# A change to a kernel

A Trainium2 kernel in raw Bass. Each change is traced through the code before it is run; then its result is given, and at the end why.

## The inputs

From the reference program:

~~~python
kernel_name = 'mk_gnn_resnorm_d4_gnn_r64_f63da3'
~~~

The reference program's inputs, by name, type and shape:

~~~text
x: float32 [50000, 128]
src: int32 [25000]
dst: int32 [25000]
edge_attr_64: float32 [25000, 64]
edge_weight: float32 [25000]
L0_gnn_W0: float32 [128, 128]
L0_gnn_b0: float32 [128]
L0_gnn_We: float32 [3, 64, 128]
L0_gnn_be: float32 [3, 128]
L0_gnn_Wg: float32 [3, 128, 512]
L0_gnn_att_src: float32 [3, 4, 128]
L0_gnn_att_dst: float32 [3, 4, 128]
L0_gnn_bg: float32 [3, 128]
L0_gnn_gamma: float32 [3, 128]
L0_gnn_beta: float32 [3, 128]
L1_gnn_W1: float32 [128, 128]
L1_gnn_b1: float32 [128]
L1_gnn_W2: float32 [128, 128]
L1_gnn_b2: float32 [128]
L2_gnn_W: float32 [128, 128]
L2_gnn_b: float32 [128]
L3_gnn_W1: float32 [256, 128]
L3_gnn_b1: float32 [128]
L3_gnn_W2: float32 [256, 128]
L3_gnn_b2: float32 [128]
~~~

## The kernel

This version passes the check below. Parts that the changes do not touch are left out, as marked.

~~~python
from contextlib import ExitStack
import concourse.bass as bass
from concourse import mybir
F32 = mybir.dt.float32
I32 = mybir.dt.int32
ALU = mybir.AluOpType
ACT = mybir.ActivationFunctionType
AX = mybir.AxisListType
P = 128
D = 128
DE = 64
HEADS = 4
# ... lines 13 to 17 left out
ROW = 256
QUAD = P // GB
STEP = QUAD // HEADS
KEY, COEF, SELF, ALPHA = 2, 3, 6, 8
def sizes(n_nodes, n_edges):
    nb = max(-(-n_edges // (P * GB)), -(-(n_nodes + 1) // (2 * P * GB)))
# ... lines 24 to 37 left out
def skewed(eng, total, lag, step, span=2):
    lo = (lag + 1 + span) // 2 * 2
    hi = lo + max(total - lo, 0) // span * span
    def fixed(n):
        step(lambda behind: Batch(0, n - behind, span) if 0 <= n - behind < total else None)
    for n in range(min(lo, total + lag)):
        fixed(n)
    if hi > lo:
        with eng.Fori(0, (hi - lo) // span, 1) as i:
            for u in range(span):
                step(lambda behind: Batch(i, lo + u - behind, span))
    for n in range(hi, total + lag):
        fixed(n)
# ... lines 51 to 53 left out
class Chain:
    def __init__(self, eng, sem, per_turn=0):
        self.eng, self.sem, self.n, self.per_turn, self.turn = eng, sem, 0, per_turn, None
    def begin(self, turn):
        assert self.turn is None or self.n == self.per_turn, (self.n, self.per_turn)
        self.turn, self.n = turn, 0
    def step(self, ins):
        self.n += 1
        ins.then_inc(self.sem, 1)
        self.eng.wait_ge(self.sem, self.turn.count(self.per_turn, self.n) if self.turn else self.n)
# ... lines 64 to 87 left out
    def __init__(self, slots, nodes, rows=None):
        self.slots, self.nodes, self.rows = slots, nodes, rows
def program(nc, io, n_nodes, n_edges):
    nb, n_slots, n_rows_nodes = sizes(n_nodes, n_edges)
    n_tiles = nb * GB
# ... lines 93 to 95 left out
    with ctx:
        def sb(name, shape, dt=F32):
            return ctx.enter_context(nc.sbuf_tensor(name, shape, dt))
# ... lines 99 to 117 left out
        meta = sb("meta", [P, n_tiles, 12])
# ... lines 119 to 149 left out
        node_map = sb("node_map", [P, 2, n_tiles, 4])
        src_map, dst_map = node_map[:, 0, :, :], node_map[:, 1, :, :]
# ... lines 152 to 235 left out
        def edge_structure():
            with ExitStack() as c, Semaphores(nc) as sem:
                def s(name, shape, dt=F32):
                    return c.enter_context(nc.sbuf_tensor(name, shape, dt))
# ... lines 240 to 259 left out
                with nc.Block() as block:
# ... lines 261 to 325 left out
                    def _(dve):
# ... lines 327 to 393 left out
                        st(nc.vector.tensor_copy(parts(meta[:, :, 1]), bank[6][:, 2 * rq:4 * rq].rearrange("p (j q) -> p j q", j=2)))
                        st(nc.vector.memset(val[:, 1, :], 1.0))
                        st(nc.vector.tensor_tensor(val[:, 2, :], tst[:, :], row_no[:, :], ALU.mult))
                        st(nc.vector.tensor_scalar(tail_bound[:, :], tst[:, :], 0.5, 2.0 * FAR, ALU.subtract, ALU.mult))
# ... lines 398 to 402 left out
                        for k in range(2):
                            st(nc.vector.tensor_scalar(parts(dst_map[:, :, 1 + k]),
                                                       bank[2][:, 2 * k * rq:(2 * k + 2) * rq].rearrange("p (j q) -> p j q", j=2),
                                                       1.0, None, ALU.add))
                        st(nc.vector.memset(dst_map[:, :, 3], 1.0))
# ... lines 408 to 412 left out
        def layer_weights(w_first, b_first, beta_col, bias):
            with ExitStack() as c, Semaphores(nc) as sem:
                def s(name, shape, dt=F32):
                    return c.enter_context(nc.sbuf_tensor(name, shape, dt))
# ... lines 417 to 425 left out
                with nc.Block() as block:
# ... lines 427 to 457 left out
                    def _(dve):
                        st = Chain(dve, chain).step
# ... lines 460 to 476 left out
                        st(nc.vector.tensor_tensor(flat_w, flat_w, head_av[:, :].unsqueeze(2).to_broadcast([P, 3 * HEADS, D]),
                                                   ALU.subtract))
# ... lines 479 to 487 left out
                        for l in range(3):
                            st(nc.vector.scalar_tensor_tensor(bias[:, l, 0, :], bias[:, l, 0, :], bias_av[:, l:l + 1], fold[:, l, :],
                                                              ALU.subtract, ALU.subtract))
# ... lines 491 to 495 left out
        def node_chain(w_first, b_first, beta_col, bias):
            n_batches = 2 * nb
            with ExitStack() as c, Semaphores(nc) as sem:
                def s(name, shape, dt=F32):
                    return c.enter_context(nc.sbuf_tensor(name, shape, dt))
# ... lines 501 to 521 left out
                placed, fetched = (ctx.enter_context(nc.semaphore(f"map_{what}")) for what in ("placed", "fetched"))
                b_x, b_rows, b_y, b_t = bank[0], bank[1], bank[2:5], [None, bank[5], bank[6]]
                def node_rows(l, b):
                    return batch_rows(tables[l].nodes, b.batch())
                def flat(t):
                    return t[:, :, :].rearrange("p g d -> p (g d)")
                with nc.Block() as block:
                    @block.sync
                    def _(sp):
# ... lines 531 to 566 left out
                        skewed(sp, n_batches, 12, step, 4)
# ... lines 568 to 573 left out
                    def _(pool):
                        skip = nc.gpsimd.to_reg(n_rows_nodes - 1)
                        def place(t):
                            nc.gpsimd.indirect_dma_start(
                                out=row_map, out_offset=bass.IndirectOffsetOnAxis(ap=slot_node[:, t:t + 1], axis=0),
                                in_=dst_map[:, t, :], in_offset=None, bounds_check=skip, oob_is_err=False).then_inc(placed, 16)
                        def fetch(t):
                            nc.gpsimd.indirect_dma_start(
                                out=src_map[:, t, :], out_offset=None, in_=row_map,
# ... lines 583 to 589 left out
                        def map_step(t):
                            for u in (t, t + 1):
                                if u < n_tiles:
                                    place(u)
                                else:
                                    fetch(u - n_tiles)
                        for n in range(n_batches + 7):
                            if 7 <= n:
                                add_rows(1, n - 7)
                            if n < n_batches:
                                hold(pool, first_made, n - 2)
                                if n == nb:
                                    pool.wait_ge(placed, 16 * n_tiles)
# ... lines 603 to 607 left out
                        pool.wait_ge(fetched, 16 * n_tiles)
                    @block.tensor
                    def _(pe):
# ... lines 611 to 658 left out
                        skewed(pe, n_batches, 7, step, 4)
                    @block.scalar
                    def _(act):
# ... lines 662 to 720 left out
                        skewed(act, n_batches, 10, step, 4)
                    @block.vector
                    def _(dve):
                        def beta_k(l):
                            return beta_w[:, l:l + 1, :].to_broadcast([P, GB, D])
                        def invert(l, b):
                            r = b.half
                            dve.wait_ge(dev_made[l], b.count(1, 1))
                            nc.vector.reciprocal(dev[l][r][:, :], dev[l][r][:, :]).then_inc(inverse[l], 1)
# ... lines 730 to 780 left out
                        def last_invert(b):
                            r = b.half
                            dve.wait_ge(z_dev, b.count(1, 1))
                            nc.vector.reciprocal(dev[3][r][:, :], dev[3][r][:, :]).then_inc(z_inverse, 1)
# ... lines 785 to 835 left out
                        skewed(dve, n_batches, 10, step, 4)
        def first_slots(w_first, b_first, beta_col):
            with ExitStack() as c, Semaphores(nc) as sem:
                def pairs(name, shape=(P, GB * P)):
                    return [c.enter_context(nc.sbuf_tensor(f"{name}{r}", list(shape), F32)) for r in range(2)]
                def fours(name):
                    return [c.enter_context(nc.sbuf_tensor(f"{name}{r}", [P, GB * P], F32)) for r in range(4)]
                xt, hidden = pairs("slot_xt"), pairs("slot_hidden")
                ht, rows, pick, pick_t = (fours(n) for n in ("slot_ht", "slot_rows", "slot_pick", "slot_pick_t"))
                x = [c.enter_context(nc.sbuf_tensor(f"slot_x{r}", [P, GB, D], F32)) for r in range(4)]
                gathered = [ctx.enter_context(nc.semaphore(f"gathered_raw{r}")) for r in range(4)]
                now_key = pairs("now_key", (P, GB))
                scores = [c.enter_context(nc.sbuf_tensor(f"slot_scores{r}", [P, P], F32)) for r in range(4)]
                ea = [c.enter_context(nc.sbuf_tensor(f"slot_ea{r}", [DE, GB * P], F32)) for r in range(4)]
# ... lines 850 to 859 left out
                with nc.Block() as block:
                    @block.sync
                    def _(sp):
                        sp.dma_start(tail_list, dst_row[P - 1:P, :]).then_inc(tails_in, 16)
                        sp.wait_ge(tails_in, 16)
                        for k in range(n_tails):
                            n = min(P, n_tiles - k * P)
# ... lines 867 to 900 left out
                        skewed(sp, nb, 4, step, 4)
# ... lines 902 to 918 left out
                    def _(pe):
# ... lines 920 to 966 left out
                        skewed(pe, nb, 2, step, 64)
                    @block.scalar
                    def _(act):
# ... lines 970 to 994 left out
                        skewed(act, nb, 2, step, 4)
                    @block.vector
                    def _(dve):
                        def step(at):
                            b = at(0)
                            if b:
                                r = b.half
                                t = bass.ds(b.batch() * GB, GB)
                                nc.vector.tensor_copy(now_key[r][:, :], meta[:, t, KEY]).then_inc(key_read, 1)
# ... lines 1004 to 1020 left out
                        skewed(dve, nb, 2, step, 4)
        def edge_scores(l, first, second, t_in, t_mid, t_out, start, end, solo=False):
            n_part, patch = end - start, l and not start
            with ExitStack() as c, Semaphores(nc) as sem:
                def s(name, shape, dt=F32):
                    return c.enter_context(nc.sbuf_tensor(f"{name}_s{l + 3 * solo}", shape, dt))
# ... lines 1027 to 1042 left out
                gathered = [ctx.enter_context(nc.semaphore(f"gathered{l + 3 * solo}_{r}")) for r in range(4)]
                tails_in = ctx.enter_context(nc.semaphore(f"tails_in{l + 3 * solo}"))
# ... lines 1045 to 1067 left out
                with nc.Block() as block:
                    @block.sync
                    def _(sp):
# ... lines 1071 to 1075 left out
                        def load_rows(b, h):
# ... lines 1077 to 1079 left out
                            sp.dma_start(flat(x[h][b.slot]), batch_rows(t_in.nodes, 2 * start + b.twin(h).batch())).then_inc(x_in[h][b.slot], 16)
# ... lines 1081 to 1088 left out
                        def store_middle(b, h):
# ... lines 1090 to 1092 left out
                            sp.dma_start(batch_rows(t_mid.nodes, 2 * start + b.twin(h).batch()), flat(mid[h][b.slot])).then_inc(mid_stored[h][b.slot], 16)
                        def store_rows(b, h):
# ... lines 1095 to 1097 left out
                            sp.dma_start(batch_rows(t_out.nodes, 2 * start + b.twin(h).batch()), flat(z[h][b.slot])).then_inc(z_stored[h][b.slot], 16)
# ... lines 1099 to 1162 left out
                        skewed(sp, n_part, 6 if solo else 5, step_solo if solo else step_two if first else step_one, 4)
# ... lines 1164 to 1171 left out
                    def _(pool):
# ... lines 1173 to 1195 left out
                        if l == 0:
                            nc.gpsimd.tensor_copy(src_row[:, :], src_map[:, :, 0]).then_inc(rows_known, 1)
                            pool.wait_ge(rows_known, 1)
                        if patch:
                            for k in range(n_tails):
                                n = min(P, n_tiles - k * P)
# ... lines 1202 to 1215 left out
                    def _(pe):
# ... lines 1217 to 1342 left out
                        skewed(pe, n_part, 3 if solo else 1 if first else 3, step_solo if solo else step_two if first else step_one, 4)
                    @block.scalar
                    def _(act):
# ... lines 1346 to 1454 left out
                        skewed(act, n_part, 3 if solo else 2, step_solo if solo else step_two if first else step_one, 4)
                    @block.vector
                    def _(dve):
# ... lines 1458 to 1462 left out
                        def difference(b):
# ... lines 1464 to 1467 left out
                            nc.vector.tensor_tensor(flat(delta[r]), flat(src_got[b.slot]), b_spread[:, :],
                                                    ALU.subtract).then_inc(delta_made, 1)
                        def middle(b, h):
# ... lines 1471 to 1491 left out
                        def scale(b, h):
                            n = nth(b, h)
                            dve.wait_ge(z_dev, n.count(1, 1))
                            nc.vector.reciprocal(dev[side(b, h)][:, :], dev[side(b, h)][:, :]).then_inc(z_inverse, 1)
# ... lines 1496 to 1498 left out
                        def step_two(at):
# ... lines 1500 to 1509 left out
                            if b:
                                residual(b, 1)
                                scale(b, 0)
                                middle(b, 1)
                                moments(b, 1)
                            b = at(0)
                            if b:
# ... lines 1517 to 1519 left out
                                middle(b, 0)
# ... lines 1521 to 1541 left out
                        def step_solo(at):
# ... lines 1543 to 1546 left out
                            if b:
                                residual(b, 0)
                                middle(b, 0)
# ... lines 1550 to 1554 left out
                        skewed(dve, n_part, 3 if solo else 2, step_solo if solo else step_two if first else step_one, 4)
        def softmax(layer):
            with ExitStack() as c, Semaphores(nc) as sem:
                lr, sr = (c.enter_context(nc.sbuf_tensor(f"{n}_{layer}", [rq, HEADS, ROW], F32)) for n in ("edge_r", "self_r"))
                inverse = c.enter_context(nc.sbuf_tensor(f"inverse_{layer}", [P, 2, 4 * rq], F32))
                shift = c.enter_context(nc.sbuf_tensor(f"self_shift_{layer}", [P, HEADS], F32))
                ends_made, turned, chain, edge_in, self_in, edge_ready, shift_made, self_spread, self_ready, less_max, edge_exp, self_exp = (
# ... lines 1562 to 1574 stand in the diff
                with nc.Block() as block:
                    @block.sync
                    def _(sp):
# ... lines 1578 to 1582 left out
                    def _(pool):
                        if layer == 0:
                            pool.wait_ge(ew_out, 1)
                        pool.wait_ge(edge_in, 32)
# ... lines 1587 to 1605 stand in the diff
                                st(nc.gpsimd.tensor_tensor(meta[:, :, SELF + k], dst_map[:, :, 1 + k], dst_map[:, :, 1 + k], ALU.mult))
                            st(nc.gpsimd.tensor_tensor(coef[0], coef[0], w_part[:, :], ALU.mult))
                    @block.scalar
                    def _(act):
                        if layer == 0:
                            act.wait_ge(ew_turned, 1)
                            for k in range(3):
                                ins = nc.scalar.copy(ew_rows[:, k, :], bank[4 + k][0:rq, 0:ROW])
                            ins.then_inc(ew_out, 1)
# ... lines 1615 to 1617 left out
                            ins = nc.scalar.activation(sr[:, h, :], seg_f[:, h, :], ACT.Identity, bias=shift[0:rq, h:h + 1])
                        ins.then_inc(self_ready, 1)
                        act.wait_ge(less_max, 1)
# ... lines 1621 to 1626 stand in the diff
                            pe.wait_ge(ew_ready, 2)
                            nc.tensor.matmul(bank[7][:, 0:3], ones[:, :], ew_sum[:, 0:3], start=True, stop=True)
                            for k in range(3):
# ... lines 1630 to 1632 left out
                            ins.then_inc(ew_turned, 1)
# ... lines 1634 to 1649 left out
                    def _(dve):
                        ch = Chain(dve, chain)
                        st = ch.step
                        if layer == 0:
                            nc.vector.tensor_reduce(ew_sum[:, 0:3], ew[:, :, :], AX.X, ALU.add).then_inc(ew_ready, 1)
                            dve.wait_ge(ew_ready, 1)
                            for k in range(3):
                                ins = nc.vector.tensor_scalar(ew[:, k, :], ew[:, k, :], be1[:, k:k + 1], None, ALU.add)
                            ins.then_inc(ew_ready, 1)
# ... lines 1659 to 1664 stand in the diff
                        dve.wait_ge(self_in, 32)
                        st(nc.vector.tensor_tensor(sr[:, :, :], sr[:, :, :], tail_bound[:, :].unsqueeze(1).to_broadcast([rq, HEADS, ROW]),
                                                   ALU.min))
# ... lines 1668 to 1670 left out
                        for h in range(HEADS):
                            c_h = att_shift[0:rq, layer, h:h + 1]
                            ins = nc.vector.scalar_tensor_tensor(lr[:, h, :], seg_f[:, h, :], c_h, lr[:, h, :], ALU.subtract, ALU.add)
# ... lines 1674 to 1679 left out
                        nc.vector.tensor_tensor(lr[:, :, :], lr[:, :, :], seg_f[:, :, :], ALU.subtract).then_inc(less_max, 1)
                        nc.vector.tensor_tensor(sr[:, :, :], sr[:, :, :], seg_f[:, :, :], ALU.subtract).then_inc(less_max, 1)
# ... lines 1682 to 1687 left out
                        for k in range(2):
                            dve.wait_ge(sum_turned, k + 1)
                            st(nc.vector.reciprocal(inverse[:, k, :], bank[4 + k][:, 0:4 * rq]))
                            for h in (2 * k, 2 * k + 1):
                                o = (h % 2) * 2 * rq
                                st(nc.vector.tensor_tensor(meta[:, :, ALPHA + h].rearrange("p (q j) -> p j q", j=2),
                                                           bank[2 + k][:, o:o + 2 * rq].rearrange("p (j q) -> p j q", j=2),
                                                           inverse[:, k, o:o + 2 * rq].rearrange("p (j q) -> p j q", j=2), ALU.mult))
        def carry(dve, b, sems, tails, flags, carried, sums, dve_pace):
# ... lines 1697 to 1704 left out
            nc.vector.tensor_tensor(carried[r][:, :, :], flags[:, :, 0:2], t[:, 0:GB].unsqueeze(2).to_broadcast([P, GB, 2]),
# ... lines 1706 to 1708 left out
        def attend(l):
            last = l == 2
            with ExitStack() as c, Semaphores(nc) as sem:
                def s(name, shape, dt=F32):
                    return c.enter_context(nc.sbuf_tensor(f"{name}_m{l}", shape, dt))
# ... lines 1714 to 1718 left out
                part, half_sum, agg = (pairs(n) for n in ("part", "half_sum", "agg"))
# ... lines 1720 to 1743 left out
                with nc.Block() as block:
                    @block.sync
                    def _(sp):
# ... lines 1747 to 1812 left out
                        skewed(sp, nb, 6 if last else 7, step_last if last else step, 4)
# ... lines 1814 to 1822 left out
                    def _(pool):
                        def step(at):
                            b = at(0)
                            if b:
                                r = b.half
                                pool.wait_ge(m_made, b.count(4, 4))
                                nc.gpsimd.tensor_tensor(flat(part[r]), flat(part[r]), flat(half_sum[r]), ALU.add).then_inc(parts_added, 1)
# ... lines 1830 to 1835 left out
                        if last:
                            for b in range(nb):
# ... lines 1838 to 1842 left out
                                nc.gpsimd.tensor_tensor(flat(part[r]), flat(part[r]), flat(half_sum[r]), ALU.add).then_inc(parts_added, 1)
                                raw_rows(b, (2, 3))
                        else:
                            skewed(pool, nb, 0, step, 4)
                    @block.tensor
                    def _(pe):
# ... lines 1849 to 1854 left out
                        def sum_edges(b):
# ... lines 1856 to 1859 left out
                            for k in range(GB):
                                ins = nc.tensor.matmul(b_sum[r][:, k * P:(k + 1) * P], part[r][:, k, :], pick[b.slot][:, k, :],
# ... lines 1862 to 1932 left out
                        skewed(pe, nb, 2 if last else 5, step_last if last else step, 4)
                    @block.scalar
                    def _(act):
                        nc.scalar.activation(warm[:, :], eps[:, :], ACT.Sqrt)
                        def weigh(b, k):
                            r = b.half
                            if k == 0:
                                hold(act, carry_added, b.count(1, -1))
                                nc.scalar.copy(now[r][:, :, :], meta[:, bass.ds(b.batch() * GB, GB), :]).then_inc(now_read, 1)
# ... lines 1942 to 1944 left out
                            nc.scalar.activation(part[r][:, k, :], b_h[k % n_h][:, 0:D], ACT.Copy, scale=now[r][:, k, ALPHA:ALPHA + 1])
# ... lines 1946 to 2030 left out
                        skewed(act, nb, 3 if last else 5, step_last if last else step, 4)
                    @block.vector
                    def _(dve):
                        nc.vector.memset(tails[1][:, :], 0.0).then_inc(tails_zero, 1)
                        dve.wait_ge(tails_zero, 1)
                        def combine_heads(b, k):
# ... lines 2037 to 2039 left out
                            for to, j in ((part[r][:, k, :], 2), (half_sum[r][:, k, :], 3)):
# ... lines 2041 to 2043 left out
                        def layer_norm(b):
# ... lines 2045 to 2047 left out
                            nc.vector.reciprocal(dev[r][:, :], dev[r][:, :]).then_inc(inverse, 1)
# ... lines 2049 to 2063 left out
                        def finish(b):
# ... lines 2065 to 2071 left out
                            else:
                                nc.vector.scalar_tensor_tensor(to[:, :, :], to[:, :, :], 0.0,
                                                               beta_w[:, l + 1:l + 2, :].to_broadcast([P, GB, D]), ALU.max,
# ... lines 2075 to 2086 left out
                        def scale(b):
                            r = b.half
                            dve.wait_ge(z_dev_made, b.count(1, 1))
                            nc.vector.reciprocal(z_dev[r][:, :], z_dev[r][:, :]).then_inc(z_inverse, 1)
# ... lines 2091 to 2146 left out
                        skewed(dve, nb, 3 if last else 4, step_last if last else step, 4)
        def convolve(n, mode, norm, t_in, t_out, t_res, weights, bias_io, nodes=None):
            sage, placing = mode == "sage", t_out is final
            m = 2 if sage else int(mode[3])
            with ExitStack() as c, Semaphores(nc) as sem:
                def s(name, shape, dt=F32):
                    return c.enter_context(nc.sbuf_tensor(f"{name}_c{n}", shape, dt))
# ... lines 2154 to 2161 left out
                gathered = [ctx.enter_context(nc.semaphore(f"gathered_c{n}_{r}")) for r in range(4)]
                placed = [ctx.enter_context(nc.semaphore(f"placed_c{n}_{r}")) for r in range(4)]
# ... lines 2164 to 2171 left out
                if nodes:
                    from_rows, mid_rows, out_rows, first, second, offset = nodes
# ... lines 2174 to 2184 left out
                def even(b):
                    return nodes and b and b.slot % 2 == 0
                b_sum, b_own, b_y = bank[0:2], bank[2:4], bank[4:6]
                finished = z_made if norm else z_read
                def flat(t):
                    return t[:, :, :].rearrange("p g d -> p (g d)")
                with nc.Block() as block:
                    @block.sync
                    def _(sp):
# ... lines 2194 to 2196 left out
                        if nodes:
# ... lines 2198 to 2201 left out
                        def load_nodes(b):
# ... lines 2203 to 2205 left out
                            sp.dma_start(flat(nx[r]), batch_rows(from_rows.nodes, b.batch() + offset)).then_inc(nx_in[r], 16)
                        def store_node_middle(b):
# ... lines 2208 to 2210 left out
                            sp.dma_start(batch_rows(mid_rows.nodes, b.batch() + offset), flat(nmid[r])).then_inc(nmid_stored[r], 16)
                        def store_nodes(b):
# ... lines 2213 to 2215 left out
                            sp.dma_start(batch_rows(out_rows.nodes, b.batch() + offset), flat(nz[r])).then_inc(nz_stored[r], 16)
# ... lines 2217 to 2231 left out
                        def step(at):
                            b = at(0)
                            if b:
                                load_own(b)
# ... lines 2236 to 2254 stand in the diff
                                sp.wait_ge(nz_stored[r], 16 * ((n_own + 1 - r) // 2))
                        if not placing:
                            for r in range(4):
# ... lines 2258 to 2283 left out
                    def _(pe):
                        pe.wait_ge(w_in, 16 * n_w)
                        if nodes:
# ... lines 2287 to 2292 left out
                        def sum_edges(b):
# ... lines 2294 to 2297 left out
                            for k in range(GB):
                                ins = nc.tensor.matmul(b_sum[r][:, k * P:(k + 1) * P], got[b.slot][:, k, :], pick[r][:, k, :],
                                                       start=k == 0, stop=sage, skip_group_check=True)
                            ins.then_inc(summed, 1)
                        def add_own(b):
                            r = b.half
                            pe.wait_ge(x_in[b.slot], b.ring4(16))
                            if sage:
# ... lines 2306 to 2315 left out
                        def product(b):
# ... lines 2317 to 2319 left out
                            for k in range(GB):
                                ins = nc.tensor.matmul(b_y[r][:, k * D:(k + 1) * D], agg[r][:, k, :], ws[0][:, :],
                                                       start=False, stop=True, skip_group_check=True)
                                if sage:
# ... lines 2324 to 2341 left out
                        def node_product(b):
                            pe.wait_ge(n_bias, b.ring(1))
                            for g in range(GB):
                                ins = nc.tensor.matmul(b_node[:, g * D:(g + 1) * D], nht[:, g, :], nw2[:, :],
# ... lines 2346 to 2358 stand in the diff
                            b = at(1)
                            if b:
                                sum_edges(b)
                            node_steps(at)
# ... lines 2363 to 2368 stand in the diff
                            if b:
                                add_own(b)
                        def step_gcn_norm(at):
# ... lines 2372 to 2380 left out
                        def step_sage_relu(at):
                            b = at(1)
                            if b:
                                add_own(b)
                                sum_edges(b)
                            node_steps(at)
# ... lines 2387 to 2392 stand in the diff
                            b = at(3)
                            if b:
                                product(b)
                            b = at(0)
                            if b:
                                add_own(b)
                            b = at(1)
# ... lines 2400 to 2408 stand in the diff
                        act.wait_ge(banks_open, 3 if nodes else 2)
                        def set_bias(b):
                            hold(act, z_read, b.count(1, -1))
                            nc.scalar.copy(b_y[b.half][:, :], bias[:, :]).then_inc(bias_set, 1)
                        def diagonals(b):
                            r = b.half
                            nc.scalar.copy(now_own[r][:, :, :], meta[:, bass.ds(b.batch() * GB, GB), :]).then_inc(own_read, 1)
                            act.wait_ge(own_read, b.count(1, 1))
                            hold(act, own_added, b.count(1, -1))
                            for k in range(GB):
                                ins = nc.scalar.activation(own[r][:, k, :], ident[:, :], ACT.Copy,
                                                           scale=now_own[r][:, k, SELF + m:SELF + m + 1])
                            ins.then_inc(own_made, 1)
                        def sums_out(b):
# ... lines 2423 to 2425 left out
                            if sage:
# ... lines 2427 to 2447 left out
                        def node_middle_out(b):
                            r = b.slot // 2
                            act.wait_ge(nmid_turned, b.ring(1))
                            hold(act, nmid_stored[r], b.ring4(16, -16))
                            nc.scalar.copy(flat(nmid[r]), b_turn[:, :]).then_inc(nmid_made, 1)
                            hold(act, nz_read, b.ring(1, -1))
                            nc.scalar.copy(b_node[:, :], nb2[:, :]).then_inc(n_bias, 1)
# ... lines 2455 to 2459 left out
                        def node_normalise(b):
                            r = b.slot // 2
                            act.wait_ge(nz_scaled, b.ring(1))
                            for g in range(GB):
                                ins = nc.scalar.activation(nz[r][:, g, :], nz[r][:, g, :], ACT.Identity,
# ... lines 2465 to 2480 stand in the diff
                            b = at(0)
# ... lines 2482 to 2492 stand in the diff
                            b = at(4)
                            if b:
# ... lines 2495 to 2505 left out
                        def step_sage_norm(at):
# ... lines 2507 to 2514 left out
                            if b:
                                normalise(b)
# ... lines 2517 to 2523 stand in the diff
                        dve.wait_ge(tails_zero, 1)
                        def build(b):
                            r = b.half
                            nc.vector.tensor_copy(now[r][:, :, :], meta[:, bass.ds(b.batch() * GB, GB), :]).then_inc(now_read, 1)
                            dve.wait_ge(now_read, b.count(1, 1))
                            hold(dve, summed, b.count(1, -1))
                            for k in range(GB):
                                ins = nc.vector.tensor_scalar(pick[r][:, k, :], iota[:, :], now[r][:, k, KEY:KEY + 1],
                                                              now[r][:, k, COEF + m:COEF + m + 1], ALU.is_equal, ALU.mult)
                            ins.then_inc(pick_made, 1)
                        def residual(b):
# ... lines 2535 to 2540 left out
                            if not norm:
# ... lines 2542 to 2558 left out
                        def scale(b):
                            r = b.half
                            dve.wait_ge(z_dev, b.count(1, 1))
                            nc.vector.reciprocal(dev[r][:, :], dev[r][:, :]).then_inc(z_inverse, 1)
# ... lines 2563 to 2585 left out
                        def node_scale(b):
                            r = b.slot // 2
                            dve.wait_ge(nz_dev, b.ring(1))
                            nc.vector.reciprocal(ndev[r][:, :], ndev[r][:, :]).then_inc(nz_inverse, 1)
# ... lines 2590 to 2592 left out
                        def step_relu(at):
                            b = at(0)
                            if b:
                                build(b)
# ... lines 2597 to 2609 stand in the diff
                        def step_gcn_norm(at):
                            b = at(2)
                            if b:
# ... lines 2613 to 2621 left out
                        def step_sage_norm(at):
# ... lines 2623 to 2634 left out
                            b = at(3)
                            if b:
                                residual(b)
# ... lines 2638 to 2644 stand in the diff
        early_x = raw_early.enter_context(nc.sbuf_tensor("early_x", [P, early_from[2], D], F32))
        gathered_early, dst_in = (ctx.enter_context(nc.semaphore(x)) for x in ("gathered_early", "dst_in"))
        edge_structure()
        first = ExitStack()
        with first:
            w_first = first.enter_context(nc.sbuf_tensor("w_first", [P, D], F32))
            b_first = first.enter_context(nc.sbuf_tensor("b_first", [P, 2], F32))
            beta_col = first.enter_context(nc.sbuf_tensor("beta_col", [P, 3], F32))
            with ExitStack() as rows_first:
                bias = rows_first.enter_context(nc.sbuf_tensor("bias", [P, 3, GB, D], F32))
# ... lines 2655 to 2658 left out
        edge_scores(0, (io["L1_gnn_W1"], io["c_L1_gnn_b1"]), (io["L1_gnn_W2"], io["b_L1_gnn_b2"]), t[3], t[4], t[5], 0, nb)
        softmax(0)
        attend(0)
# ... lines 2662 to 2677 stand in the diff
    import concourse.bacc as _bacc
    from concourse import mybir as _mybir
    from concourse.bass_utils import run_bass_kernel_spmd as _run
    a = {k: _np.asarray(v) for k, v in inputs.items()}
    n_nodes, n_edges = a["x"].shape[0], a["src"].shape[0]
    nb, n_slots, n_rows_nodes = sizes(n_nodes, n_edges)
    assert n_rows_nodes > n_nodes
    rq, n_tiles = n_slots // ROW, n_slots // P
# ... lines 2686 to 2689 left out
    def part(v):
        return _np.ascontiguousarray(_np.moveaxis(v.reshape((n_tiles, P) + v.shape[1:]), 0, 1))
# ... lines 2692 to 2700 left out
    io = {
        "x": padded(a["x"], n_rows_nodes),
        "dst3": _np.stack([around[:-2], around[1:-1], around[2:]]).reshape(3, rq, ROW),
        "w_rows": w.reshape(rq, ROW), "w_part": part(w), "row_no": row_no.reshape(rq, ROW), "src_part": part(src), "dst_part": part(dst),
# ... lines 2705 to 2716 left out
        "L1_gnn_W1": _np.ascontiguousarray(a["L1_gnn_W1"].T), "L1_gnn_W2": _np.ascontiguousarray(a["L1_gnn_W2"].T),
        "L2_gnn_W": a["L2_gnn_W"], "L3_gnn_W1": a["L3_gnn_W1"], "L3_gnn_W2": a["L3_gnn_W2"],
# ... lines 2719 to 2731 left out
~~~

## The check

Each version is built for the chip and then run in the instruction-level simulator with its race detector on. The run must end, and the outputs must be finite and agree with the reference within bounds. A version can fail by a data race, a semaphore race, a deadlock, NaN or inf, wrong values, a read of memory that it has not written, or a refusal by the build. The simulator fills memory that was never written with NaN and refuses most reads of bytes that still belong to an earlier tile.

## Change 1, to the kernel above

~~~diff
--- before.py
+++ after.py
@@ -1562,13 +1562,12 @@
                     sem(x) for x in ("ends_made", "turned", "chain", "edge_in", "self_in", "edge_ready", "shift_made", "self_spread",
                                      "self_ready", "less_max", "edge_exp", "self_exp"))
                 summed, edge_turned, sum_turned = (sem(x) for x in ("summed", "edge_turned", "sum_turned"))
+                deg, pos_deg, w_deg = node_map[:, :, :, 1:3], node_map[:, :, :, 3], node_map[:, :, :, 1]
+                coef = [meta[:, :, COEF + k] for k in range(3)]
+                ew_ready, ew_turned, ew_out, coef_chain, degrees, roots, inverses = (sem(x) for x in (
+                    "ew_ready", "ew_turned", "ew_out", "coef_chain", "degrees", "roots", "inverses"))
                 if layer == 0:
-                    powers = c.enter_context(nc.sbuf_tensor("powers", [P, 2], F32))
                     ew_sum = c.enter_context(nc.sbuf_tensor("ew_sum", [P, 4], F32))
-                    ew_ready, ew_turned, ew_out, coef_chain = (sem(x) for x in (
-                        "ew_ready", "ew_turned", "ew_out", "coef_chain"))
-                    deg, pos_deg, w_deg = node_map[:, :, :, 1:3], node_map[:, :, :, 3], node_map[:, :, :, 1]
-                    coef = [meta[:, :, COEF + k] for k in range(3)]
                 def head_columns(h, j):
                     at = ((h % 2) * 2 + j) * rq
                     return slice(at, at + rq)
@@ -1587,19 +1586,17 @@
                         for h in range(HEADS):
                             ins = nc.gpsimd.tensor_tensor(lr[:, h, :], lr[:, h, :], ew_rows[:, layer, :], ALU.add)
                         ins.then_inc(edge_ready, 1)
+                        st = Chain(pool, coef_chain).step
                         if layer == 0:
-                            st = Chain(pool, coef_chain).step
-                            st(nc.gpsimd.memset(powers[:, 0:1], -1.0))
-                            st(nc.gpsimd.memset(powers[:, 1:2], -0.5))
+                            st(nc.gpsimd.memset(meta[:, :, COEF:COEF + 2], 0.0))
+                            st(nc.gpsimd.memset(meta[:, :, SELF:SELF + 2], 0.0))
                             st(nc.gpsimd.tensor_scalar(coef[2], dst_map[:, :, 2], 1.0, 1.0, ALU.subtract, ALU.max))
-                            st(nc.gpsimd.tensor_tensor(coef[2], coef[2], powers[:, 0:1].to_broadcast([P, n_tiles]), ALU.pow))
                             st(nc.gpsimd.tensor_scalar(pos_deg, w_deg, 0.0, None, ALU.is_gt))
                             st(nc.gpsimd.tensor_tensor(w_deg, w_deg, pos_deg, ALU.mult))
                             st(nc.gpsimd.tensor_scalar(w_deg, w_deg, 1.0, None, ALU.add))
-                            st(nc.gpsimd.tensor_tensor(w_deg, w_deg, pos_deg, ALU.subtract))
-                            for part in (src_map, dst_map):
-                                for k in range(2):
-                                    st(nc.gpsimd.tensor_tensor(part[:, :, 1 + k], part[:, :, 1 + k], powers[:, 1:2].to_broadcast([P, n_tiles]), ALU.pow))
+                            nc.gpsimd.tensor_tensor(w_deg, w_deg, pos_deg, ALU.subtract).then_inc(degrees, 1)
+                        if layer == 2:
+                            pool.wait_ge(inverses, 1)
                             st(nc.gpsimd.tensor_tensor(w_deg, w_deg, pos_deg, ALU.mult))
                             for k in range(2):
                                 st(nc.gpsimd.tensor_tensor(coef[k], src_map[:, :, 1 + k], dst_map[:, :, 1 + k], ALU.mult))
@@ -1621,6 +1618,9 @@
                         nc.scalar.activation(lr[:, :, :], lr[:, :, :], ACT.Exp).then_inc(edge_exp, 1)
                         act.wait_ge(less_max, 2)
                         nc.scalar.activation(sr[:, :, :], sr[:, :, :], ACT.Exp).then_inc(self_exp, 1)
+                        if layer == 0:
+                            act.wait_ge(degrees, 1)
+                            nc.scalar.sqrt(deg, deg).then_inc(roots, 1)
                     @block.tensor
                     def _(pe):
                         if layer == 0:
@@ -1659,6 +1659,13 @@
                             dve.wait_ge(ew_turned, 1)
                             st(nc.vector.scalar_tensor_tensor(ew_mean[:, :], bank[7][:, 0:3], 1.0 / n_edges, be1[:, :],
                                                               ALU.mult, ALU.add))
+                        if layer == 1:
+                            nc.vector.reciprocal(coef[2], coef[2])
+                            nc.vector.reciprocal(dst_map[:, :, 1], dst_map[:, :, 1])
+                            nc.vector.reciprocal(dst_map[:, :, 2], dst_map[:, :, 2])
+                        if layer == 2:
+                            nc.vector.reciprocal(src_map[:, :, 1], src_map[:, :, 1])
+                            nc.vector.reciprocal(src_map[:, :, 2], src_map[:, :, 2]).then_inc(inverses, 1)
                         nc.vector.scalar_tensor_tensor(shift[:, :], att_shift[:, layer, :], -1.0,
                                                        ew_mean[:, layer:layer + 1].to_broadcast([P, HEADS]),
                                                        ALU.mult, ALU.add).then_inc(shift_made, 1)
@@ -2236,19 +2243,19 @@
                             b = at(1)
                             if b and norm:
                                 load_residual(b)
-                            b = at(3)
+                            b = at(0)
                             if even(b):
                                 load_nodes(b)
                             b = at(6 if norm else 4)
                             if b and not placing:
                                 store(b)
-                            b = at(6)
+                            b = at(4)
                             if even(b):
                                 store_node_middle(b)
-                            b = at(9)
+                            b = at(7)
                             if even(b):
                                 store_nodes(b)
-                        skewed(sp, nb, 9 if nodes else 6 if norm else 4, step, 4)
+                        skewed(sp, nb, 7 if nodes else 6 if norm else 4, step, 4)
                         if nodes:
                             for r in range(2):
                                 sp.wait_ge(nmid_stored[r], 16 * ((n_own + 1 - r) // 2))
@@ -2346,13 +2353,13 @@
                                                        start=False, stop=True, skip_group_check=True)
                             ins.then_inc(ny_made, 1)
                         def node_steps(at):
-                            b = at(4)
+                            b = at(2)
                             if even(b):
                                 node_middle(b)
-                            b = at(5)
+                            b = at(3)
                             if even(b):
                                 node_product(b)
-                            b = at(3)
+                            b = at(1)
                             if even(b):
                                 node_hidden(b)
                         def step_gcn_relu(at):
@@ -2363,6 +2370,7 @@
                             b = at(2)
                             if b:
                                 product(b)
+                            b = at(0)
                             if even(b):
                                 node_turn(b)
                             b = at(1)
@@ -2387,6 +2395,7 @@
                             b = at(2)
                             if b:
                                 product(b)
+                            b = at(0)
                             if even(b):
                                 node_turn(b)
                         def step_sage_norm(at):
@@ -2400,9 +2409,9 @@
                             if b:
                                 sum_edges(b)
                         if sage:
-                            skewed(pe, nb, 5 if nodes else 3 if norm else 2, step_sage_norm if norm else step_sage_relu, 4)
+                            skewed(pe, nb, 3 if nodes or norm else 2, step_sage_norm if norm else step_sage_relu, 4)
                         else:
-                            skewed(pe, nb, 5 if nodes else 2, step_gcn_norm if norm else step_gcn_relu, 4)
+                            skewed(pe, nb, 3 if nodes else 2, step_gcn_norm if norm else step_gcn_relu, 4)
                     @block.scalar
                     def _(act):
                         nc.scalar.activation(warm[:, :], eps[:, :], ACT.Sqrt)
@@ -2465,16 +2474,16 @@
                                                            bias=nshift[r][:, g:g + 1], scale=ndev[r][:, g:g + 1])
                             ins.then_inc(nz_made, 1)
                         def node_steps(at):
-                            b = at(3)
+                            b = at(1)
                             if even(b):
                                 node_relu(b)
+                            b = at(2)
+                            if even(b):
+                                node_middle_out(b)
                             b = at(4)
                             if even(b):
-                                node_middle_out(b)
-                            b = at(6)
-                            if even(b):
                                 node_deviation(b)
-                            b = at(7)
+                            b = at(5)
                             if even(b):
                                 node_normalise(b)
                         def step_relu(at):
@@ -2482,11 +2491,11 @@
                             if b and not sage:
                                 diagonals(b)
                             node_steps(at)
-                            b = at(2 if sage else 1)
+                            b = at(2 if sage and not nodes else 1)
                             if b:
                                 set_bias(b)
                                 sums_out(b)
-                            b = at(2)
+                            b = at(0)
                             if even(b):
                                 node_turned(b)
                         def step_gcn_norm(at):
@@ -2517,7 +2526,7 @@
                         if norm:
                             skewed(act, nb, 4, step_sage_norm if sage else step_gcn_norm, 4)
                         else:
-                            skewed(act, nb, 7 if nodes else 2 if sage else 1, step_relu, 4)
+                            skewed(act, nb, 5 if nodes else 2 if sage else 1, step_relu, 4)
                     @block.vector
                     def _(dve):
                         nc.vector.memset(tails[1][:, :], 0.0).then_inc(tails_zero, 1)
@@ -2597,13 +2606,13 @@
                             b = at(1)
                             if b:
                                 carry_over(b)
-                            b = at(6)
+                            b = at(4)
                             if even(b):
                                 node_scale(b)
                             b = at(2)
                             if b:
                                 residual(b)
-                            b = at(5)
+                            b = at(3)
                             if even(b):
                                 node_residual(b)
                                 node_moments(b)
@@ -2638,7 +2647,7 @@
                         if norm:
                             skewed(dve, nb, 4 if sage else 3, step_sage_norm if sage else step_gcn_norm, 4)
                         else:
-                            skewed(dve, nb, 6 if nodes else 2, step_relu, 4)
+                            skewed(dve, nb, 4 if nodes else 2, step_relu, 4)
         t = tables + [final]
         early_from = (36, 64, 64)
         raw_early = ExitStack()
@@ -2662,16 +2671,15 @@
         edge_scores(1, None, (io["L2_gnn_W"], io["b_L2_gnn_b"]), t[5], None, t[6], 0, nb)
         softmax(1)
         attend(1)
-        middle = (nb + 1) // 2
+        spare = nb // 2 * 2 + 1
         third = (t[6], t[7], t[8], (io["L3_gnn_W1"][0:D, :], io["c_L3_gnn_b1"]), (io["L3_gnn_W2"][0:D, :], io["b_L3_gnn_b2"]))
-        edge_scores(2, third[3], third[4], *third[0:3], 0, middle)
-        edge_scores(2, third[3], third[4], *third[0:3], middle, nb, True)
+        edge_scores(2, third[3], third[4], *third[0:3], 0, nb, True)
         softmax(2)
         attend(2)
-        convolve(0, "gcn0", False, t[3], t[4], None, (io["L1_gnn_W1"],), io["b_L1_gnn_b1"], third + (2 * (nb - middle) + 1,))
+        convolve(0, "gcn0", False, t[3], t[4], None, (io["L1_gnn_W1"],), io["b_L1_gnn_b1"], third + (spare,))
         convolve(1, "gcn0", True, t[4], t[5], t[3], (io["L1_gnn_W2"],), io["b_L1_gnn_b2"])
         convolve(2, "gcn1", True, t[5], t[6], t[5], (io["L2_gnn_W"],), io["b_L2_gnn_b"])
-        convolve(3, "sage", False, t[6], t[7], None, (io["L3_gnn_W1"][D:, :], io["L3_gnn_W1"][0:D, :]), io["b_L3_gnn_b1"])
+        convolve(3, "sage", False, t[6], t[7], None, (io["L3_gnn_W1"][D:, :], io["L3_gnn_W1"][0:D, :]), io["b_L3_gnn_b1"], third + (1,))
         convolve(4, "sage", True, t[7], t[8], t[6], (io["L3_gnn_W2"][D:, :], io["L3_gnn_W2"][0:D, :]), io["b_L3_gnn_b2"])
 def kernel(**inputs):
     import numpy as _np
~~~

### Trace

1. The hunks, in order.
- softmax head: `deg`, `coef` and the semaphores exist for every layer; new `degrees`, `roots`, `inverses`; `powers` goes.
- softmax pool: layer 0 gains memsets of `meta` columns 3:5 and 6:8, loses the `pow` ops, ends on `degrees`; the coefficient products move to layer 2 behind `inverses`.
- softmax act: layer 0 takes `sqrt(deg, deg)` in `node_map`.
- softmax dve: five in-place reciprocals, three in layer 1, two in layer 2.
- convolve sp: `load_nodes` lag 3 to 0, `store_node_middle` 6 to 4, `store_nodes` 9 to 7.
- convolve pe: node steps two trips earlier; `node_turn` to lag 0 in both relu steps.
- convolve act: node steps two earlier; `set_bias`, `sums_out` at lag 1 for sage with nodes.
- convolve dve: node steps two earlier.
- program: one `edge_scores(2, ..., 0, nb, True)`; `convolve(3)` gains node work at offset 1, `convolve(0)` at offset `spare`.

2. Pool, layer 0. Every `st` increments `coef_chain` and waits on it. The memsets, `coef[2]` (column 5), `pos_deg` and the two `w_deg` updates are thus ordered. The last subtract follows a completed `st` and raises `degrees` to 1. `dst_map[:, :, 2]` is read before that increment, and ACT overwrites it only after `act.wait_ge(degrees, 1)`.

3. Why the memsets? Earlier, columns 3, 4, 6, 7 were written in layer 0; now only in layer 2. `attend` copies `meta[:, bass.ds(...), :]`, all 12 columns, into `now`. The memsets write those four columns and `coef[2]` writes column 5 before `attend(0)`. No unwritten byte reaches that copy through this change.

4. The square root. `deg` is `node_map[:, :, :, 1:3]`, shape [128, 2, n_tiles, 2], fp32 SBUF, in place, three free dims. The value `w_deg*pos + 1 - pos` is 1 where the degree is not positive and `w_deg` otherwise, so it is positive. Column 2 of `dst_map` is a count plus 1.0. `src_map` is filled by the `fetch` DMAs, as it was for the `pow`. `roots` is incremented and no printed line waits on it. The first readers are the reciprocals in `softmax(1)` and `softmax(2)`, several `nc.Block()` scopes later. The kernel hands `meta` between blocks with no semaphore anywhere, so the block boundary is the ordering it rests on; the definition of that boundary is not printed.

5. The reciprocals. In layer 1 the three touch `meta` column 5 and `node_map[:, 1]` columns 1 and 2: disjoint elements, no read of one another's output. The next DVE op writes `shift` from `att_shift` and `ew_mean`, unrelated bytes. Pool in layer 1 only adds into `lr`. In layer 2 the reciprocal of `src_map[:, :, 1]` carries no increment; the one on column 2 raises `inverses`. Does that cover column 1? The Trainium skill, "PSUM — Partial Sum Buffer", gives VectorE a strict FIFO queue and says an attached increment fires at completion. The kernel's `ins.then_inc` on the last of a loop is the same form. `pool.wait_ge(inverses, 1)` precedes the first read.

6. The values. 1/sqrt(deg) equals pow(deg, -0.5), and 1/max(cnt-1, 1) equals pow(.., -1). The Trainium skill, "ScalarE: Activation LUTs", warns of a loose sqrt budget and measures 58 ULP on [1,2), about 7e-6 relative. `COEF` and `SELF` are first used in `build` and `diagonals` of `convolve`, which run after `softmax(2)`. `pos_deg` in column 3 must survive from layer 0; the only printed later access to the maps is the read `src_map[:, :, 0]` at `l == 0`, which precedes `softmax(0)`.

7. Node coverage. There are 2·nb node batches. Before: the first call covered 0 to 2·middle-1, the solo call n_part = nb-middle batches from 2·middle, and `convolve(0)` the rest at offset 2(nb-middle)+1. `even(b)` picks b = 0, 2, ..., ceil(nb/2) of them. With nb = 10, middle = 5: offset 11 gives 11, 13, ..., 19, so solo covered 10, 12, ..., 18, that is `2*start + 2b` for h = 0. Now solo covers 0, 2, ..., 18; offset 1 gives 1, ..., 9; `spare` = 11 gives 11, ..., 19. Complete. With nb = 9: offset 1 gives 1, ..., 9, `spare` = 9 gives 9, ..., 17; batch 9 is done twice in different blocks with equal results. `patch = l and not start` is now true together with `solo`; those lines are left out.

8. Do the deferred rows collide with `convolve(3)`? It takes `t_in = t[6]`, `t_out = t[7]` and node tables `t[6]`, `t[7]`, `t[8]`. Node work reads `t[6].nodes`, writes `t[7].nodes` and `t[8].nodes`. Each table has separate `slots` and `nodes`. `convolve(2)` (t_out `t[6]`) runs before, so if its store wrote `.nodes` rows the deferred read would see them changed; `load_own` and `store` are left out. `t[8]` is `final` or a table, written by `convolve(4)` afterwards in a later block.

9. Cycles, gcn relu, node batch b, trip numbers. SP `load_nodes` b; PE `node_turn` b; ACT `node_turned` b (last in its step); PE `node_hidden` b+1; ACT `node_relu` b+1; PE `node_middle` b+2; ACT `node_middle_out` b+2; PE `node_product` b+3; DVE `node_residual` b+3; ACT `node_deviation` b+4; DVE `node_scale` b+4; ACT `node_normalise` b+5; SP stores b+4 and b+7. Every producer sits at the same or an earlier trip. All PE, ACT and DVE node lags moved by exactly 2, so their order among themselves is unchanged. `b_turn` is shared: for b = 2, trip 2 on PE runs `node_middle(0)` then `node_turn(2)`, the earlier order of trip 4. `hold(act, nz_read, b.ring(1, -1))` at trip b+2 needs `node_residual(b-2)` at trip b+1, earlier.

10. SP. `load_nodes` moved by 3, to trip b, ahead of PE's `node_turn` in the same trip. Its buffer `nx[r]`, r = slot//2, was last used by b-4, done by trip b-1 at `node_residual`. `store(b)` at lag 4 and `store_node_middle` at lag 4 wait on work of trips two earlier.

11. Sage relu with nodes, a new pairing. PE trip n: `add_own(n-1)`, `sum_edges(n-1)`, node steps, `product(n-2)`, `node_turn(n)`. ACT trip n: node steps, `set_bias(n-1)`, `sums_out(n-1)`, `node_turned(n)`. With lag 2, ACT would wait in `node_relu` at trip n for `node_hidden`, which is fine, while lag 1 hands `product(n-1)` at trip n+1 its bias and sums from trip n. `set_bias(n-1)` holds for `z_read` of n-3, DVE trip n-1. `sums_out(n-1)` needs PE's first two calls of trip n, which need DVE `build` of trip n-1 and buffers of n-3. No cycle shows. Banks: `b_sum`, `b_own`, `b_y` take 0 to 5; the assignment of `b_node`, `b_turn` and the SBUF sizes for sage with nodes are left out, so no space total can be formed.

12. Loop lengths. The largest lags are SP 7, PE 3, ACT 5, DVE 4, each equal to the new `skewed` lag. PE: lo = (3+1+4)//2·2 = 8, above every lag, so the dynamic body never indexes below batch 0; the tail runs to total+lag and finishes the last even batch.

13. Weighing. No printed line yields a certain fault. The riskiest new access is pool's read of `src_map[:, :, 1]` after an unsignalled reciprocal, closed by `.then_inc(inverses, 1)` on the next DVE instruction and `pool.wait_ge(inverses, 1)`. Open risks, by order met: SBUF space at build for sage with nodes, the build's acceptance of `nc.scalar.sqrt` on this pattern, `solo` with `patch`, and a race in the unprinted waits. The forecast is a pass.

Verdict before the run: it passes the check (chance of passing: 62 in 100).

### Result

The version passed the check. It also gave the right result on a Trainium2 chip.

## Why change 1 passed

A near version read memory that it had not written, or went out of bounds:

~~~text
RuntimeError: Attempt to read data for sbuf tensor meta (id: 13) accessed memory that's partially uninitialized
~~~

From that version to this one:

~~~diff
--- before.py
+++ after.py
@@ -1589,4 +1589,6 @@
                         st = Chain(pool, coef_chain).step
                         if layer == 0:
+                            st(nc.gpsimd.memset(meta[:, :, COEF:COEF + 2], 0.0))
+                            st(nc.gpsimd.memset(meta[:, :, SELF:SELF + 2], 0.0))
                             st(nc.gpsimd.tensor_scalar(coef[2], dst_map[:, :, 2], 1.0, 1.0, ALU.subtract, ALU.max))
                             st(nc.gpsimd.tensor_scalar(pos_deg, w_deg, 0.0, None, ALU.is_gt))
~~~

The weak place is `meta`. The change moves the writes of `coef[0]`, `coef[1]` and `meta[:, :, SELF + k]` (columns 3, 4, 6, 7, from `COEF` = 3 and `SELF` = 6) from `layer == 0` to `layer == 2`. `attend(0)` runs before that and copies all 12 columns: `nc.scalar.copy(now[r][:, :, :], meta[:, bass.ds(b.batch() * GB, GB), :])`. The same copy stands in the earlier kernel, where the layer-0 products had already written those columns.

The two lines `memset(meta[:, :, COEF:COEF + 2], 0.0)` and `memset(meta[:, :, SELF:SELF + 2], 0.0)` write exactly those four columns in `softmax(0)`. Column 5 is still written there through `coef[2]`.

The near version lacks only these two lines, and it stopped with "sbuf tensor meta (id: 13) accessed memory that's partially uninitialized". The message names no instruction; the reader is likely that copy in `attend(0)`. The rule comes from the check and the message: a copy that reads unwritten SBUF bytes fails the run, even when the copied values may go unused afterwards. The printed lines of `attend` use only the `ALPHA` column of `now`. Whether the near version would be wrong on a chip is not run. The version with the memsets gave the right result on a chip.

The trace in hindsight. Step 3 decided it, with the right columns and the likely reader.

One false step: step 6, "the only printed later access to the maps is the read `src_map[:, :, 0]`". The `sqrt`, four reciprocals and the layer-2 products also access them; none of these writes column 3, and only the layer-2 `w_deg * pos_deg` reads it, so the conclusion holds.

Steps 4, 7, 8, 9, 10 and 11 rested on left-out lines (block boundary, solo mapping, `store`, waits, banks). Step 5 inferred VectorE completion order from a page that states queue order.

The pass settles, for the checked inputs, SBUF space, the build's acceptance of `nc.scalar.sqrt`, `solo` with `patch`, and the detector's view of the unprinted waits.

To carry over. When a change defers the writes of some columns of a shared table to a later phase, list every read of that table between the old and the new place, whole-row copies included. Check that each column such a read spans has a writer before it.
